# A change to a kernel

A Trainium2 kernel in raw Bass. Each change is traced through the code before it is run; then its result is given, and at the end why.

## The inputs

From the reference program:

~~~python
kernel_name = 'mk_audio_tower_d1_tok_audfeat512_r4_846b75'
~~~

The reference program's inputs, by name, type and shape:

~~~text
x: float32 [64, 125, 32]
L0_tok_W: float32 [128, 512]
L0_tok_b: float32 [128]
L0_attn_Wq: float32 [128, 128]
L0_attn_bq: float32 [128]
L0_attn_Wk: float32 [128, 128]
L0_attn_bk: float32 [128]
L0_attn_Wv: float32 [128, 128]
L0_attn_bv: float32 [128]
L0_attn_Wo: float32 [128, 128]
L0_attn_bo: float32 [128]
L0_attn_gamma: float32 [128]
L0_attn_beta: float32 [128]
L0_ffn_rc_w1: float32 [128, 128, 3]
L0_ffn_rc_b1: float32 [128]
L0_ffn_rc_w2: float32 [10, 128, 3]
L0_ffn_rc_b2: float32 [10]
L0_ffn_sh_w1: float32 [512, 128, 9]
L0_ffn_sh_b1: float32 [512]
L0_ffn_sh_w2: float32 [128, 512, 1]
L0_ffn_sh_b2: float32 [128]
L0_ffn_e_w1: float32 [10, 128, 512]
L0_ffn_e_b1: float32 [10, 512]
L0_ffn_e_w2: float32 [10, 512, 128]
L0_ffn_e_b2: float32 [10, 128]
L0_ffn_ln_g: float32 [128]
L0_ffn_ln_b: float32 [128]
~~~

## The kernel

This version passes the check below.

~~~python
from collections import namedtuple
from contextlib import ExitStack
import numpy as np
import concourse.bass as bass
from concourse import mybir
F32 = mybir.dt.float32
F32R = mybir.dt.float32r
ALU = mybir.AluOpType
ACT = mybir.ActivationFunctionType
AX = mybir.AxisListType
P = 128
B, LX, FEATS = 64, 125, 32
STRIDE, PATCH = 8, 16
T = 1 + (LX - PATCH) // STRIDE
N = B * T
NT = N // P
D = 128
KP = PATCH * FEATS // P
JX = 2 * (T - 1) + KP
H, DH = 8, 16
R = H * T
EPS = 1e-5
NEG = -1e30
E, DHID = 10, 512
HC = DHID // P
KSH, KRC = 9, 3
HALVES = [(0, 512), (512, N)]
X_PARTS = [2, 4, NT]
TILES = [range(0, 4), range(4, NT)]
TILE_RANGE = [slice(0, 4), slice(4, NT)]
G4 = 4
NG = B // G4
C_BQ, C_BK, C_BV, C_RC1 = range(4)
C_SH1 = 4
C_E1 = C_SH1 + HC
C_SH2 = C_E1 + E * HC
C_E2 = C_SH2 + 1
C_N = C_E2 + E
R_TOK, R_BO, R_GAMMA, R_BETA, R_RC2, R_LNG, R_LNB = range(7)
R_N = 7
KQ = H + 3 * DH
VCOLS = 32 + DH
HW = N // 2
FHALVES = [(0, HW), (HW, N)]
END_TILES = [range(0, HW // P), range(HW // P, NT)]
NC1 = 2
Job = namedtuple("Job", "expert chunk")
JOBS = [Job(e, c) for e in [None] + list(range(E)) for c in range(HC)]
NJ = len(JOBS)
NU = E + 1
OUT0 = 4
NHID, NTT = 5, 3
NRAW, NWE, NGB = 4, 3, 3
LAG = 4
END_LAG = LAG
ACT_TILES = 2
LX_JOB, GT_STEP = 1, 3
NET = 4
CTX_PARTS = [(0, 32), (32, 48), (48, B)]
QKV_BANK = [(4, 5), (6, 7), (0, 1)]
def last_job(e):
    return HC * (e + 2) - 1
SPLITS = {0: [(1, 0), (1, 1)], 1: [(2, 0), (2, 1)]}
for _e in range(NWE, E):
    SPLITS[last_job(_e - NWE) + LAG + 1] = [(_e, 0)]
    SPLITS[last_job(_e - NWE) + LAG + 3] = [(_e, 1)]
GATES = {last_job(_e - NGB) + END_LAG + 1: _e for _e in range(NGB, E)}
def dve_low(j):
    return j % 2 == 1
def lows(j, dve):
    return sum(dve_low(n) == dve for n in range(j + 1))
def ending(step):
    u, c = divmod(step - END_LAG, HC)
    return u if u >= 0 and c == HC - 1 else None
def conv_pieces(taps, half):
    lo, hi = FHALVES[half]
    mid = taps // 2
    out = []
    for tap in [mid] + [k for k in range(taps) if k != mid]:
        d = (tap - mid) * B
        a, b = max(lo, -d), min(hi, N - d)
        if a < b:
            out.append((tap, a, b, a + d))
    return out
def build(nc, xT, wtok, wqkvo, wrc1, wrc2, wsh1, wsh2, we1, we2, cols, rows, qmask, kmask, ident, tri, out):
    with ExitStack() as ctx:
        def sb(name, shape, dt=F32, scope=ctx):
            return scope.enter_context(nc.sbuf_tensor(name, shape, dt))
        sems = {}
        def S(name):
            if name not in sems:
                sems[name] = ctx.enter_context(nc.semaphore(name))
            return sems[name]
        xT_s = sb("xT_s", [P, 2, JX // 2, B])
        wtok_s = sb("wtok_s", [P, KP, D])
        wqkvo_s = sb("wqkvo_s", [P, 4, D])
        wrc2_s = sb("wrc2_s", [P, KRC, E])
        wrc1_s = sb("wrc1_s", [P, KRC, D])
        wrc1_h = sb("wrc1_h", [P, KRC, D], F32R)
        wrc1_l = sb("wrc1_l", [P, KRC, D], F32R)
        raw = sb("raw", [P, KSH * DHID])
        wsh1_h = sb("wsh1_h", [P, KSH, DHID], F32R)
        wsh1_l = sb("wsh1_l", [P, KSH, DHID], F32R)
        wsh2_s = sb("wsh2_s", [P, HC, D])
        wsh2_h = sb("wsh2_h", [P, HC, D], F32R)
        wsh2_l = sb("wsh2_l", [P, HC, D], F32R)
        cols_s = sb("cols_s", [P, C_N])
        hcol = sb("hcol", [P, HC])
        rows_s = sb("rows_s", [P, R_N, D])
        ident_s = sb("ident_s", [P, P])
        tri_s = sb("tri_s", [P, E, E])
        rawr = raw[:].rearrange("p (s n) -> p s n", n=KSH * DHID // NRAW)[:, :, 0:2 * DHID]
        raw9 = raw[:].rearrange("p (k n) -> p k n", k=KSH)
        h = sb("h", [P, NT, D])
        x1 = sb("x1", [P, NT, D])
        x1bo = sb("x1bo", [P, NT, D])
        hbeta = sb("hbeta", [P, NT, D])
        xnT = sb("xnT", [P, N])
        cT = sb("cT", [P, T, B])
        xh = sb("xh", [P, N], F32R)
        xl = sb("xl", [P, N], F32R)
        gatesT = cT[0:E].rearrange("e l b -> e (l b)")
        o, on, rT, h2 = x1bo, x1, xnT, h
        zT = x1bo[:].rearrange("p i d -> p (i d)")
        yt = [t[:].rearrange("p i d -> p (i d)") for t in (x1, hbeta)]
        spare = xT_s[:].rearrange("p a j b -> p (a j b)")
        cx = spare[:, 0:2 * N].rearrange("p (l k b) -> p l k b", k=2, b=B)
        x3 = spare[:, 0:NT * D].rearrange("p (i d) -> p i d", d=D)
        z = spare[:, NT * D:2 * NT * D].rearrange("p (i d) -> p i d", d=D)
        stats = sb("stats", [P, 4, NT, 6])
        mv = sb("mv", [P, 4, NT, 2])
        veps = sb("veps", [P, 4, NT])
        rstd = sb("rstd", [P, 4, NT])
        nmr = sb("nmr", [P, 4, NT])
        mhalf = sb("mhalf", [P, NT])
        b2c = sb("b2c", [P, E])
        mx = sb("mx", [R, B])
        nmx = sb("nmx", [R, B], F32R)
        ones_f = sb("ones_f", [R, B])
        ones_r = sb("ones_r", [R, B], F32R)
        qm_f = sb("qm_f", [H, R])
        km_f = sb("km_f", [H, R])
        att = ExitStack()
        QR = sb("QR", [KQ + 1, R, B], F32R, att)
        KR = sb("KR", [KQ + 1, R, B], F32R, att)
        qk = sb("qk", [P, 4, N], F32R, att)
        vT = sb("vT", [P, N], F32, att)
        VR = sb("VR", [P, VCOLS, B], F32, att)
        ET = qk[:].bitcast(F32).rearrange("p n (j r) -> p n j r", r=R)[:, :, 0:G4]
        att.close()
        ctx_rows = ExitStack()
        CR = sb("CR", [DH, R * 2, B], F32, ctx_rows)
        ctx_rows.close()
        CR4 = CR[:].rearrange("e (r k) b -> e r k b", k=2)
        WE_h = sb("WE_h", [P, NWE, 2 * DHID], F32R)
        WE_l = sb("WE_l", [P, NWE, 2 * DHID], F32R)
        Gb = sb("Gb", [P, NGB, N])
        rr = sb("rr", [P, 2, N])
        ex = sb("ex", [P, 2, N])
        tt = sb("tt", [P, NTT, N])
        hh = sb("hh", [P, NHID, 2, NC1 + HW], F32R)
        hl = sb("hl", [P, NHID, 2, NC1 + HW], F32R)
        L = sb("L", [P, NT, E])
        m1 = sb("m1", [P, NT])
        Ld = sb("Ld", [P, NT, E])
        Lx = sb("Lx", [P, NT, E])
        gt, eq = (Gb[:, k, 0:NT * E * E].rearrange("p (i e f) -> p i e f", i=NT, e=E) for k in range(2))
        rank = sb("rank", [P, NT, E])
        gates = sb("gates", [P, NT, E])
        den = sb("den", [P, NT])
        v_dram = nc.dram_tensor("v_feat", (D, N), F32, kind="Internal").ap()
        qk_dram = nc.dram_tensor("qk_feat", (4, D, N), F32, kind="Internal").ap()
        g_dram = nc.dram_tensor("gates_feat", (E, N), F32, kind="Internal").ap()
        psum = ctx.enter_context(nc.psum_tensor("psum", [P, 8, 512], F32))
        ps = [psum[:, i, :] for i in range(8)]
        block = ctx.enter_context(nc.Block())
        def halves(ap):
            return ap.rearrange("p (h n) -> p h n", h=2)
        def pre_activations(j):
            return psum[:, 2 * (j % 2):2 * (j % 2) + 2, 0:HW]
        def tiles3(ap, n):
            return ap[:, 0:n * D].rearrange("p (i d) -> p i d", d=D)
        def tile_list(t):
            return [t[:, i, :] for i in range(NT)]
        def bank_tiles(banks, groups):
            return [ps[b][:, (i - g[0]) * D:(i - g[0] + 1) * D] for b, g in zip(banks, groups) for i in g]
        h_t, x1_t, x3_t, on_t, h2_t, z_t = (tile_list(t) for t in (h, x1, x3, on, h2, z))
        o_ps = bank_tiles((0, 1), TILES)
        z_ps = bank_tiles((0, 1), END_TILES)
        def ln_tiles(n, k):
            return (END_TILES if n == 3 else TILES)[k]
        def tile_range(n, k):
            return slice(ln_tiles(n, k)[0], ln_tiles(n, k)[-1] + 1)
        def gather_chunk(queue, k, c):
            bs = slice(*CTX_PARTS[k])
            queue.dma_start(spare[c * DH:(c + 1) * DH, 0:2 * N].rearrange("p (n b) -> p n b", b=B)[:, :, bs],
                            CR[:, 2 * c * T:2 * (c + 1) * T, bs]).then_inc(S(f"c_in{k}"), 16)
        @block.sync
        def _(sp):
            for dst, src in ((qm_f, qmask), (km_f, kmask)):
                sp.dma_start(dst[:], src).then_inc(S("ld_mask"), 16)
            for k, tiles in enumerate(X_PARTS):
                a = 2 * X_PARTS[k - 1] + 1 if k else 0
                b = 2 * tiles + 1
                sp.dma_start(xT_s[:, :, a:b], xT[:, :, a:b]).then_inc(S(f"ld_x{k}"), 16)
                if k == 0:
                    sp.dma_start(wtok_s[:], wtok).then_inc(S("ld_tok"), 16)
            for dst, src in ((rows_s, rows), (ident_s, ident), (cols_s, cols), (tri_s, tri)):
                sp.dma_start(dst[:], src).then_inc(S("ld_cst"), 16)
            sp.dma_start(wqkvo_s[:], wqkvo).then_inc(S("ld_qkvo"), 16)
            for k in range(3):
                sp.dma_start(raw9[:, 3 * k:3 * k + 3, :], wsh1[:, 3 * k:3 * k + 3, :]).then_inc(S("ld_sh1"), 16)
            sp.dma_start(wsh2_s[:], wsh2).then_inc(S("ld_sh2"), 16)
            sp.dma_start(wrc1_s[:], wrc1).then_inc(S("ld_rc"), 16)
            sp.dma_start(wrc2_s[:], wrc2).then_inc(S("ld_rc"), 16)
            for low in range(2):
                for hf, (lo, hi) in enumerate(HALVES):
                    for m in range(2):
                        n = 2 * m + low
                        sp.wait_ge(S("qkl_done" if low else "qkh_done"), 2 * hf + m + 1)
                        sp.dma_start(qk_dram[n][:, lo:hi], qk[:, n, lo:hi].bitcast(F32)).then_inc(S(f"qk_out{n}"), 16)
            for dst, k, n in ((QR, 0, 0), (QR, 1, 0), (KR, 0, 2), (KR, 2, 2), (QR, 2, 1), (KR, 1, 3)):
                sp.wait_ge(S(f"qk_out{n}"), 32)
                a = H + k * DH
                sp.dma_start(dst[a:a + DH].bitcast(F32).rearrange("e (c l) b -> e c (l b)", c=H),
                             qk_dram[n].rearrange("(c e) n -> e c n", e=DH)).then_inc(S("rows_in"), 16)
            sp.wait_ge(S("v_done"), 2)
            sp.dma_start(v_dram, vT[:]).then_inc(S("v_out"), 16)
            sp.wait_ge(S("ones_done"), 1)
            sp.dma_start(KR[KQ:KQ + 1, :, :].bitcast(F32), ones_r[:].bitcast(F32)).then_inc(S("ones_in"), 16)
            sp.wait_ge(S("v_out"), 16)
            sp.wait_ge(S("pool_cst"), 3)
            for c in range(H):
                sp.dma_start(VR[c * T:(c + 1) * T, 0:DH, :],
                             v_dram[c * DH:(c + 1) * DH, :].rearrange("e (l b) -> l e b", b=B)).then_inc(S("v_in"), 16)
            for k in range(2):
                sp.wait_ge(S("nmx_done"), k + 1)
                bs = slice(k * B // 2, (k + 1) * B // 2)
                sp.dma_start(QR[KQ:KQ + 1, :, bs].bitcast(F32), nmx[:, bs].bitcast(F32)).then_inc(S(f"mrow_in{k}"), 16)
            def load_expert(e):
                if e >= NRAW:
                    sp.wait_ge(S("we_l_done"), 2 * (e - NRAW + 1))
                    sp.wait_ge(S("we_h_done"), 2 * (e - NRAW + 1))
                sp.dma_start(rawr[:, e % NRAW, 0:DHID], we1[:, e, :]).then_inc(S(f"ld_e{e % NRAW}"), 16)
                sp.dma_start(rawr[:, e % NRAW, DHID:2 * DHID], we2[:, e].rearrange("p c d -> p (c d)")).then_inc(S(f"ld_e{e % NRAW}"), 16)
            sp.wait_ge(S("sh1_split"), 1)
            for e in range(NRAW):
                load_expert(e)
            for k, (_, b1) in enumerate(CTX_PARTS):
                sp.wait_ge(S("num_done"), b1 // G4)
                sp.wait_ge(S("den_done"), b1 // G4)
                for c in range(0, H, 2 if k == len(CTX_PARTS) - 1 else 1):
                    gather_chunk(sp, k, c)
            for e in range(NRAW, E):
                load_expert(e)
            for i in range(NT):
                sp.wait_ge(S("out_done"), i + 1)
                sp.dma_start(out[:, 2 * i:2 * i + 2, :].rearrange("b t d -> t b d"), z[:, i, :]).then_inc(S("stored"), 16)
            sp.wait_ge(S("stored"), 16 * NT)
        @block.gpsimd
        def _(pool):
            pool.memset(mhalf[:], -0.5).then_inc(S("pool_cst"), 1)
            pool.memset(VR[:], 1.0).then_inc(S("pool_cst"), 1)
            pool.memset(ones_f[:], 1.0).then_inc(S("pool_cst"), 1)
            pool.wait_ge(S("pool_cst"), 3)
            def inv_std(n, k):
                pool.wait_ge(S("var_done"), 2 * n + k + 1)
                sl = tile_range(n, k)
                pool.tensor_tensor(rstd[:, n, sl], veps[:, n, sl], mhalf[:, sl], ALU.pow).then_inc(S("rstd_done"), 1)
            for k in range(2):
                inv_std(0, k)
            pool.wait_ge(S("x1_act"), 2 * ACT_TILES)
            pool.wait_ge(S("x1_dve"), NT - 2 * ACT_TILES)
            pool.wait_ge(S("ld_cst"), 16 * 4)
            pool.tensor_tensor(x1bo[:], x1[:], rows_s[:, R_BO:R_BO + 1, :].broadcast_to([P, NT, D]), ALU.add).then_inc(S("x1bo_done"), 1)
            pool.tensor_tensor(hbeta[:], h[:], rows_s[:, R_BETA:R_BETA + 1, :].broadcast_to([P, NT, D]), ALU.add).then_inc(S("hbeta_done"), 1)
            for k in range(3):
                pool.wait_ge(S("w_h_done"), k + 1)
                ins = pool.tensor_tensor(wsh1_l[:, 3 * k:3 * k + 3, :], raw9[:, 3 * k:3 * k + 3, :], wsh1_h[:, 3 * k:3 * k + 3, :], ALU.subtract)
            ins.then_inc(S("sh1_split"), 1)
            pool.wait_ge(S("w_h_done"), 5)
            pool.tensor_tensor(wsh2_l[:], wsh2_s[:], wsh2_h[:], ALU.subtract).then_inc(S("sh2_split"), 1)
            pool.tensor_tensor(wrc1_l[:], wrc1_s[:], wrc1_h[:], ALU.subtract).then_inc(S("rc_split"), 1)
            for n in (1, 2):
                for k in range(2):
                    inv_std(n, k)
            def low(j):
                pool.wait_ge(S("hh_done"), j + 1)
                pool.tensor_tensor(hl[:, j % NHID, :, NC1:], halves(tt[:, j % NTT, :]), hh[:, j % NHID, :, NC1:], ALU.subtract)\
                    .then_inc(S("hl_pool"), 1)
            def split_low(e, m):
                pool.wait_ge(S("we_h_done"), 2 * e + m + 1)
                sl = slice(m * DHID, (m + 1) * DHID)
                pool.tensor_tensor(WE_l[:, e % NWE, sl], rawr[:, e % NRAW, sl], WE_h[:, e % NWE, sl], ALU.subtract)\
                    .then_inc(S("we_l_done"), 1)
            def accumulate(u):
                pool.wait_ge(S("yt_done"), u + 1)
                if u:
                    pool.wait_ge(S("z_add"), u)
                pool.tensor_tensor(zT, zT, yt[u % 2], ALU.add).then_inc(S("z_add"), 1)
            for m in range(2):
                split_low(0, m)
            pool.wait_ge(S("z_zero"), 1)
            for step in range(NJ + END_LAG):
                if step < NJ and not dve_low(step):
                    low(step)
                for e, m in SPLITS.get(step, ()):
                    split_low(e, m)
                u = ending(step)
                if u is not None and u < NU - 1:
                    accumulate(u)
            for k in range(2):
                inv_std(3, k)
        @block.tensor
        def _(pe):
            mm = nc.tensor.matmul
            pe.wait_ge(S("ld_tok"), 16)
            for hf in range(2):
                for i in TILES[hf]:
                    for k, tiles in enumerate(X_PARTS):
                        if i == (X_PARTS[k - 1] if k else 0):
                            pe.wait_ge(S(f"ld_x{k}"), 16)
                    col = (i - TILES[hf][0]) * D
                    for k in range(KP):
                        a = 2 * i + k // 2
                        ins = mm(ps[hf][:, col:col + D], xT_s[:, k % 2, a:a + 2, :], wtok_s[:, k, :],
                                 start=(k == 0), stop=(k == KP - 1))
                ins.then_inc(S("tok_mm"), 1)
            def transposes(src, done, banks, tag):
                for hf in range(2):
                    pe.wait_ge(S(done + "_act"), ACT_TILES * (hf + 1))
                    pe.wait_ge(S(done + "_dve"), TILES[hf][-1] + 1 - ACT_TILES * (hf + 1))
                    for i in TILES[hf]:
                        col = (i - TILES[hf][0]) * P
                        ins = nc.tensor.transpose(ps[banks[hf]][:, col:col + P], src[:, i, :], ident_s[:])
                    ins.then_inc(S(tag), 1)
            pe.wait_ge(S("ld_cst"), 16 * 4)
            transposes(x1, "x1", (2, 3), "x1T_mm")
            pe.wait_ge(S("ld_qkvo"), 16)
            for n, hf in [(0, 0), (1, 0), (0, 1), (1, 1), (2, 0), (2, 1)]:
                lo, hi = HALVES[hf]
                pe.wait_ge(S("x1T_done"), hf + 1)
                mm(ps[QKV_BANK[n][hf]][:, 0:hi - lo], wqkvo_s[:, n, :], xnT[:, lo:hi], start=True, stop=True).then_inc(S("qkv_mm"), 1)
            def group(bank, st, sm, g):
                for j in range(G4):
                    b = g * G4 + j
                    q_ap, k_ap = QR[0:KQ + sm, :, b], KR[0:KQ + sm, :, b]
                    ins = mm(ps[bank][0:R, j * R:(j + 1) * R], k_ap if sm else q_ap, q_ap if sm else k_ap,
                             start=True, stop=True)
                ins.then_inc(S(st), 1)
            pe.wait_ge(S("rows_in"), 16 * 6)
            pe.wait_ge(S("mask_done"), 2)
            pe.wait_ge(S("v_done"), 2)
            for g in range(NG):
                if g >= 4:
                    pe.wait_ge(S("mx_done"), g - 3)
                group(g % 4, "s_mm", False, g)
            def context(g):
                pe.wait_ge(S("exp_done"), g + 1)
                if g >= 4:
                    pe.wait_ge(S("num_done"), g - 3)
                    pe.wait_ge(S("den_done"), g - 3)
                for j in range(G4):
                    ins = mm(ps[4 + g % 4][0:VCOLS, j * R:(j + 1) * R], VR[:, :, g * G4 + j], ET[:, g % NET, j, :],
                             start=True, stop=True)
                ins.then_inc(S("ctx_mm"), 1)
            def residual(bank, src, tiles):
                mm(ps[bank][:, 0:len(tiles) * D], ident_s[:], src[:, tiles[0]:tiles[-1] + 1, :], start=True, stop=False)
            pe.wait_ge(S("v_in"), 16 * H)
            pe.wait_ge(S("ones_in"), 16)
            pe.wait_ge(S("mx_done"), NG)
            for g in range(NG):
                pe.wait_ge(S(f"mrow_in{g * 2 // NG}"), 16)
                if g >= 4:
                    pe.wait_ge(S("exp_done"), g - 3)
                group(g % 4, "st_mm", True, g)
                if g:
                    context(g - 1)
            context(NG - 1)
            pe.wait_ge(S("x1bo_done"), 1)
            for hf in range(2):
                residual(hf, x1bo, TILES[hf])
            for hf in range(2):
                pe.wait_ge(S("c_done"), hf + 1)
                for i in TILES[hf]:
                    ins = mm(o_ps[i], cT[:, 2 * i:2 * i + 2, :].rearrange("p l b -> p (l b)"), wqkvo_s[:, 3, :],
                             start=False, stop=(i == TILES[hf][-1]))
                ins.then_inc(S("o_mm"), 1)
            transposes(x3, "x3", (2, 3), "x3T_mm")
            def three(o_ap, w_h, w_l, x_h, x_l, first, last):
                mm(o_ap, w_h, x_h, start=first, stop=False)
                mm(o_ap, w_h, x_l, start=False, stop=False)
                return mm(o_ap, w_l, x_h, start=False, stop=last)
            def conv(bank, hf, w_h, w_l, taps):
                lo, _ = FHALVES[hf]
                pieces = conv_pieces(taps, hf)
                for n, (tap, a, b, src) in enumerate(pieces):
                    ins = three(ps[bank][:, a - lo:b - lo], w_h(tap), w_l(tap), xh[:, src:src + b - a], xl[:, src:src + b - a],
                                n == 0, n == len(pieces) - 1)
                return ins
            def up(j):
                e, c = JOBS[j]
                if j >= 2:
                    pe.wait_ge(S("a2_done"), j - 1)
                if e is not None and c == 0:
                    pe.wait_ge(S("we_l_done"), 2 * e + 1)
                cs = slice(c * P, (c + 1) * P)
                for hf, (lo, hi) in enumerate(FHALVES):
                    bank = 2 * (j % 2) + hf
                    if e is None:
                        ins = conv(bank, hf, lambda k: wsh1_h[:, k, cs], lambda k: wsh1_l[:, k, cs], KSH)
                    else:
                        ins = three(ps[bank][:, 0:HW], WE_h[:, e % NWE, cs], WE_l[:, e % NWE, cs],
                                    xh[:, lo:hi], xl[:, lo:hi], True, True)
                ins.then_inc(S("up_mm"), 1)
            def down(j):
                u, c = divmod(j, HC)
                e = JOBS[j].expert
                if dve_low(j):
                    pe.wait_ge(S("hl_dve"), lows(j, True))
                else:
                    pe.wait_ge(S("hl_pool"), lows(j, False))
                if c == 0 and u == 1:
                    pe.wait_ge(S("gT_done"), 2)
                if c == 0 and u >= 2:
                    pe.wait_ge(S("yt_done"), u - 1)
                if e is not None and c == 0:
                    pe.wait_ge(S("we_l_done"), 2 * e + 2)
                if e is None:
                    a, w_h, w_l = NC1, wsh2_h[:, c, :], wsh2_l[:, c, :]
                else:
                    sl = slice(DHID + c * P, DHID + (c + 1) * P)
                    a, w_h, w_l = 0, WE_h[:, e % NWE, sl], WE_l[:, e % NWE, sl]
                for hf in range(2):
                    ins = three(ps[OUT0 + 2 * (u % 2) + hf][:, 0:NC1 + HW - a], w_h, w_l,
                                hh[:, j % NHID, hf, a:], hl[:, j % NHID, hf, a:], c == 0, c == HC - 1)
                ins.then_inc(S("down_mm"), 1)
            pe.wait_ge(S("ld_rc"), 32)
            pe.wait_ge(S("rc_split"), 1)
            for hf in range(2):
                pe.wait_ge(S("xl_done"), hf + 1)
                conv(6 + hf, hf, lambda k: wrc1_h[:, k, :], lambda k: wrc1_l[:, k, :], KRC).then_inc(S("rc1_mm"), 1)
            pe.wait_ge(S("sh1_split"), 1)
            pe.wait_ge(S("sh2_split"), 1)
            pe.wait_ge(S("z_zero"), 3)
            for step in range(NJ + LAG):
                if step < NJ:
                    up(step)
                if step == 0:
                    pe.wait_ge(S("gelu_done"), 2)
                    for i in range(NT):
                        o_ap = ps[7][:, i * E:(i + 1) * E]
                        a = i * P
                        mm(o_ap, rT[:, a:a + P], wrc2_s[:, 1, :], start=(i == 0), stop=False)
                        for tap, d in ((2, B), (0, -B)):
                            whole = 0 <= a + d and a + d + P <= N
                            if whole:
                                ins = mm(o_ap, rT[:, a + d:a + d + P], wrc2_s[:, tap, :], start=False, stop=(i == NT - 1))
                            elif d < 0:
                                ins = mm(ps[7][B:P, i * E:(i + 1) * E], rT[:, 0:B], wrc2_s[:, tap, :], start=False, stop=False)
                            else:
                                ins = mm(ps[7][0:B, i * E:(i + 1) * E], rT[:, N - B:N], wrc2_s[:, tap, :], start=False, stop=False)
                    ins.then_inc(S("L_mm"), 1)
                if step == GT_STEP:
                    pe.wait_ge(S("gates_done"), 1)
                    for hf in range(2):
                        for i in TILES[hf]:
                            col = (i - TILES[hf][0]) * P
                            ins = nc.tensor.transpose(ps[6 + hf][0:E, col:col + P], gates[:, i, :], ident_s[:])
                        ins.then_inc(S("gT_mm"), 1)
                if step >= LAG:
                    down(step - LAG)
                if step == NJ:
                    pe.wait_ge(S("a2_done"), NJ - 1)
                    for k in range(2):
                        residual(k, x3, END_TILES[k])
            for k in range(2):
                pe.wait_ge(S("z_add"), NU + k)
                for i in END_TILES[k]:
                    ins = mm(z_ps[i], zT[:, i * P:(i + 1) * P], ident_s[:], start=False, stop=(i == END_TILES[k][-1]))
                ins.then_inc(S("z_mm"), 1)
        @block.scalar
        def _(act):
            A = nc.scalar.activation
            act.wait_ge(S("ld_mask"), 32)
            A(KR[0:H], km_f[:].rearrange("h (r o) -> h r o", o=1).broadcast_to([H, R, B]), ACT.Copy).then_inc(S("mask_done"), 1)
            act.wait_ge(S("pool_cst"), 3)
            A(ones_r[:], ones_f[:], ACT.Copy).then_inc(S("ones_done"), 1)
            act.wait_ge(S("ld_cst"), 16 * 4)
            A(hcol[:], cols_s[:, C_SH1:C_SH1 + HC], ACT.Copy, scale=0.5).then_inc(S("hcol_done"), 1)
            def normalise(n, dst, src, hf, tag):
                act.wait_ge(S("nmr_done"), 2 * n + hf + 1)
                for i in TILES[hf][:None if n == 1 else ACT_TILES]:
                    A(dst[i], src[i], ACT.Identity, bias=nmr[:, n, i:i + 1], scale=rstd[:, n, i:i + 1]).then_inc(S(tag), 1)
            for hf in range(2):
                normalise(0, x1_t, h_t, hf, "x1_act")
            for hf, (lo, hi) in enumerate(HALVES):
                act.wait_ge(S("x1T_mm"), hf + 1)
                A(xnT[:, lo:hi], ps[2 + hf][:, 0:hi - lo], ACT.Copy).then_inc(S("x1T_done"), 1)
            for hf, (lo, hi) in enumerate(HALVES):
                for n in range(2):
                    act.wait_ge(S("qkv_mm"), 2 * hf + n + 1)
                    A(qk[:, 2 * n, lo:hi], ps[QKV_BANK[n][hf]][:, 0:hi - lo], ACT.Identity,
                      bias=cols_s[:, C_BQ + n:C_BQ + n + 1]).then_inc(S("qkh_done"), 1)
            for hf, (lo, hi) in enumerate(HALVES):
                act.wait_ge(S("qkv_mm"), 4 + hf + 1)
                A(vT[:, lo:hi], ps[QKV_BANK[2][hf]][:, 0:hi - lo], ACT.Identity,
                  bias=cols_s[:, C_BV:C_BV + 1]).then_inc(S("v_done"), 1)
            for k in range(3):
                act.wait_ge(S("ld_sh1"), 16 * 3)
                A(wsh1_h[:, 3 * k:3 * k + 3, :], raw9[:, 3 * k:3 * k + 3, :], ACT.Copy).then_inc(S("w_h_done"), 1)
            act.wait_ge(S("ld_sh2"), 16)
            A(wsh2_h[:], wsh2_s[:], ACT.Copy).then_inc(S("w_h_done"), 1)
            act.wait_ge(S("ld_rc"), 32)
            A(wrc1_h[:], wrc1_s[:], ACT.Copy).then_inc(S("w_h_done"), 1)
            def denominators(g):
                act.wait_ge(S("ctx_mm"), g + 1)
                A(CR4[:, :, 1, g * G4:(g + 1) * G4].rearrange("e r b -> e b r"),
                  ps[4 + g % 4][32:VCOLS, 0:G4 * R].rearrange("e (b r) -> e b r", b=G4), ACT.Copy).then_inc(S("den_done"), 1)
            act.wait_ge(S("ET_zero"), 1)
            for g in range(NG):
                act.wait_ge(S("st_mm"), g + 1)
                if g >= NET:
                    act.wait_ge(S("ctx_mm"), g - NET + 1)
                A(ET[0:R, g % NET], ps[g % 4][0:R, 0:G4 * R].rearrange("p (j r) -> p j r", j=G4), ACT.Exp,
                  scale=float(DH) ** -0.5).then_inc(S("exp_done"), 1)
                if g:
                    denominators(g - 1)
            denominators(NG - 1)
            def split_high(e, m):
                act.wait_ge(S(f"ld_e{e % NRAW}"), 32 * (e // NRAW + 1))
                if e >= NWE:
                    act.wait_ge(S("down_mm"), last_job(e - NWE) + 1)
                sl = slice(m * DHID, (m + 1) * DHID)
                A(WE_h[:, e % NWE, sl], rawr[:, e % NRAW, sl], ACT.Copy).then_inc(S("we_h_done"), 1)
            def load_gates(e):
                act.dma_start(Gb[:, e % NGB, :], g_dram[e:e + 1, :].broadcast_to([P, N])).then_inc(S(f"Gb_in{e % NGB}"), 16)
            act.wait_ge(S("num_done"), NG)
            act.wait_ge(S("den_done"), NG)
            for c in range(1, H, 2):
                gather_chunk(act, len(CTX_PARTS) - 1, c)
            act.wait_ge(S("c_done"), 2)
            for m in range(2):
                split_high(0, m)
            for hf in range(2):
                normalise(1, on_t, o_ps, hf, "on_done")
            for hf in range(2):
                normalise(2, x3_t, h2_t, hf, "x3_act")
            for hf, (lo, hi) in enumerate(HALVES):
                act.wait_ge(S("x3T_mm"), hf + 1)
                A(xh[:, lo:hi], ps[2 + hf][:, 0:hi - lo], ACT.Copy).then_inc(S("xh_done"), 1)
            for hf, (lo, hi) in enumerate(FHALVES):
                act.wait_ge(S("rc1_mm"), hf + 1)
                A(rT[:, lo:hi], ps[6 + hf][:, 0:HW], ACT.Gelu, bias=cols_s[:, C_RC1:C_RC1 + 1]).then_inc(S("gelu_done"), 1)
            for j, (e, c) in enumerate(JOBS):
                shared = e is None
                bias = hcol[:, c:c + 1] if shared else cols_s[:, C_E1 + e * HC + c:C_E1 + e * HC + c + 1]
                act.wait_ge(S("up_mm"), j + 1)
                if j >= 2:
                    act.wait_ge(S("tt_done"), j - 1)
                A(halves(rr[:, j % 2, :]), pre_activations(j), ACT.Identity if shared else ACT.Relu, bias=bias,
                  scale=0.5 if shared else 1.0).then_inc(S("a1_done"), 1)
                A(halves(ex[:, j % 2, :]), pre_activations(j), ACT.Tanh if shared else ACT.Exp, bias=bias,
                  scale=0.5 if shared else 1.0).then_inc(S("a2_done"), 1)
                if j == LX_JOB:
                    act.wait_ge(S("Ld_done"), 1)
                    A(Lx[:], Ld[:], ACT.Exp).then_inc(S("Lx_done"), 1)
                if j == GT_STEP + 1:
                    act.wait_ge(S("gT_done"), 2)
                    act.dma_start(g_dram, gatesT).then_inc(S("g_out"), 16)
                if j == GT_STEP + 2:
                    act.wait_ge(S("g_out"), 16)
                    for e in range(NGB):
                        load_gates(e)
                for e, m in SPLITS.get(j, ()):
                    split_high(e, m)
                if j in GATES:
                    act.wait_ge(S("yt_done"), GATES[j] - NGB + 2)
                    load_gates(GATES[j])
        @block.vector
        def _(dve):
            V = nc.vector
            chain = [0]
            def link(ins):
                chain[0] += 1
                ins.then_inc(S("dve_chain"), 1)
                dve.wait_ge(S("dve_chain"), chain[0])
            def bc(row):
                return rows_s[:, row:row + 1, :]
            def ln_stats(n, src, hf):
                for i in ln_tiles(n, hf):
                    ins = V.bn_stats(stats[:, n, i, :], src[i])
                link(ins)
                for i in ln_tiles(n, hf):
                    ins = V.bn_aggr(mv[:, n, i, :], stats[:, n, i, :])
                link(ins)
                sl = tile_range(n, hf)
                V.tensor_scalar(veps[:, n, sl], mv[:, n, sl, 1], EPS, None, ALU.add).then_inc(S("var_done"), 1)
            def ln_bias(n, hf):
                dve.wait_ge(S("rstd_done"), 2 * n + hf + 1)
                sl = TILE_RANGE[hf]
                V.scalar_tensor_tensor(nmr[:, n, sl], mv[:, n, sl, 0], -1.0, rstd[:, n, sl], ALU.mult, ALU.mult)\
                    .then_inc(S("nmr_done"), 1)
            def normalise(n, dst, src, hf, tag):
                for i in ln_tiles(n, hf)[ACT_TILES:]:
                    V.tensor_scalar(dst[i], src[i], mv[:, n, i, 0:1], rstd[:, n, i:i + 1], ALU.subtract, ALU.mult)\
                        .then_inc(S(tag), 1)
            def ln_affine(n, dst, tmp, src, gain, shift, hf, tag):
                for i in ln_tiles(n, hf):
                    ins = V.scalar_tensor_tensor(tmp[i], src[i], mv[:, n, i, 0:1], rows_s[:, gain, :],
                                                 ALU.subtract, ALU.mult)
                link(ins)
                for i in ln_tiles(n, hf):
                    V.scalar_tensor_tensor(dst[i], tmp[i], rstd[:, n, i:i + 1], shift[i],
                                           ALU.mult, ALU.add).then_inc(S(tag), 1)
            dve.wait_ge(S("ld_mask"), 32)
            V.tensor_copy(QR[0:H], qm_f[:].rearrange("h (r o) -> h r o", o=1).broadcast_to([H, R, B])).then_inc(S("mask_done"), 1)
            dve.wait_ge(S("ld_cst"), 16 * 4)
            for hf in range(2):
                dve.wait_ge(S("tok_mm"), hf + 1)
                n = len(TILES[hf])
                i0 = TILES[hf][0]
                link(V.tensor_tensor(h[:, i0:i0 + n, :], tiles3(ps[hf], n), bc(R_TOK).broadcast_to([P, n, D]), ALU.add))
                ln_stats(0, h_t, hf)
            for hf in range(2):
                ln_bias(0, hf)
                normalise(0, x1_t, h_t, hf, "x1_dve")
            for hf, (lo, hi) in enumerate(HALVES):
                for n in range(2):
                    dve.wait_ge(S("qkh_done"), 2 * hf + n + 1)
                    V.scalar_tensor_tensor(qk[:, 2 * n + 1, lo:hi], ps[QKV_BANK[n][hf]][:, 0:hi - lo],
                                           cols_s[:, C_BQ + n:C_BQ + n + 1], qk[:, 2 * n, lo:hi], ALU.add, ALU.subtract)\
                        .then_inc(S("qkl_done"), 1)
            for n in range(4):
                dve.wait_ge(S(f"qk_out{n}"), 32)
            V.memset(ET[96:P], 0.0).then_inc(S("ET_zero"), 1)
            for g in range(NG):
                dve.wait_ge(S("s_mm"), g + 1)
                V.tensor_reduce(mx[:, g * G4:(g + 1) * G4], ps[g % 4][0:R, 0:G4 * R].rearrange("p (j s) -> p j s", j=G4),
                                AX.X, ALU.max).then_inc(S("mx_done"), 1)
                if (g + 1) % (NG // 2) == 0:
                    k = g // (NG // 2)
                    bs = slice(k * B // 2, (k + 1) * B // 2)
                    dve.wait_ge(S("mx_done"), g + 1)
                    V.tensor_scalar(nmx[:, bs], mx[:, bs], -1.0, None, ALU.mult).then_inc(S("nmx_done"), 1)
            def invert(k, hf):
                sl = TILE_RANGE[hf]
                den = cx[:, 2 * sl.start:2 * sl.stop, 1, slice(*CTX_PARTS[k])]
                return V.reciprocal(den, den)
            for g in range(NG):
                dve.wait_ge(S("ctx_mm"), g + 1)
                V.tensor_copy(CR4[:, :, 0, g * G4:(g + 1) * G4].rearrange("e r b -> e b r"),
                              ps[4 + g % 4][0:DH, 0:G4 * R].rearrange("e (b r) -> e b r", b=G4)).then_inc(S("num_done"), 1)
                if g == NG - 3:
                    dve.wait_ge(S("c_in0"), 16 * H)
                    invert(0, 0)
                if g == NG - 2:
                    invert(0, 1)
            for k in range(1, len(CTX_PARTS)):
                dve.wait_ge(S(f"c_in{k}"), 16 * H)
                if k < len(CTX_PARTS) - 1:
                    for hf in range(2):
                        invert(k, hf)
            for hf in range(2):
                link(invert(len(CTX_PARTS) - 1, hf))
                pos = slice(2 * TILES[hf][0], 2 * TILES[hf][-1] + 2)
                V.tensor_tensor(cT[:, pos, :], cx[:, pos, 0, :], cx[:, pos, 1, :], ALU.mult).then_inc(S("c_done"), 1)
            for hf in range(2):
                dve.wait_ge(S("o_mm"), hf + 1)
                ln_stats(1, o_ps, hf)
            for hf in range(2):
                ln_bias(1, hf)
            dve.wait_ge(S("hbeta_done"), 1)
            for hf in range(2):
                dve.wait_ge(S("on_done"), TILES[hf][-1] + 1)
                sl = TILE_RANGE[hf]
                link(V.tensor_tensor(on[:, sl, :], on[:, sl, :], bc(R_GAMMA).broadcast_to([P, len(TILES[hf]), D]), ALU.mult))
                link(V.tensor_tensor(h2[:, sl, :], on[:, sl, :], hbeta[:, sl, :], ALU.add))
                ln_stats(2, h2_t, hf)
            for hf in range(2):
                ln_bias(2, hf)
                normalise(2, x3_t, h2_t, hf, "x3_dve")
            for hf, (lo, hi) in enumerate(HALVES):
                dve.wait_ge(S("xh_done"), hf + 1)
                V.tensor_tensor(xl[:, lo:hi], ps[2 + hf][:, 0:hi - lo], xh[:, lo:hi], ALU.subtract).then_inc(S("xl_done"), 1)
            def router_a():
                dve.wait_ge(S("L_mm"), 1)
                link(V.tensor_tensor(L[:], ps[7][:, 0:NT * E].rearrange("p (i e) -> p i e", e=E),
                                     rows_s[:, R_RC2:R_RC2 + 1, 0:E].broadcast_to([P, NT, E]), ALU.add))
                link(V.tensor_reduce(m1[:], L[:], AX.X, ALU.max))
                V.tensor_tensor(Ld[:], L[:], m1[:].rearrange("p (i o) -> p i o", o=1).broadcast_to([P, NT, E]),
                                ALU.subtract).then_inc(S("Ld_done"), 1)
            def router_b():
                other = L[:].rearrange("p i (o f) -> p i o f", o=1).broadcast_to([P, NT, E, E])
                mine = L[:].rearrange("p i (e o) -> p i e o", o=1).broadcast_to([P, NT, E, E])
                V.tensor_tensor(gt, other, mine, ALU.is_gt)
                link(V.tensor_tensor(eq, other, mine, ALU.is_equal))
                link(V.tensor_tensor(eq, eq, tri_s[:].rearrange("p (o e) f -> p o e f", o=1).broadcast_to([P, NT, E, E]),
                                     ALU.mult))
                link(V.tensor_tensor(gt, gt, eq, ALU.add))
                link(V.tensor_reduce(rank[:], gt, AX.X, ALU.add))
                dve.wait_ge(S("Lx_done"), 1)
                link(V.scalar_tensor_tensor(gates[:], rank[:], 1.5, Lx[:], ALU.is_lt, ALU.mult))
                link(V.tensor_reduce(den[:], gates[:], AX.X, ALU.add))
                link(V.reciprocal(den[:], den[:]))
                V.tensor_tensor(gates[:], gates[:], den[:].rearrange("p (i o) -> p i o", o=1).broadcast_to([P, NT, E]),
                                ALU.mult).then_inc(S("gates_done"), 1)
            def activate(j):
                shared = JOBS[j].expert is None
                dve.wait_ge(S("a2_done"), j + 1)
                if j >= NTT and dve_low(j - NTT):
                    dve.wait_ge(S("hl_dve"), lows(j - NTT, True))
                if j >= NTT and not dve_low(j - NTT):
                    dve.wait_ge(S("hl_pool"), lows(j - NTT, False))
                V.scalar_tensor_tensor(tt[:, j % NTT, :], ex[:, j % 2, :], 1.0, rr[:, j % 2, :],
                                       ALU.add if shared else ALU.min, ALU.mult if shared else ALU.add)\
                    .then_inc(S("tt_done"), 1)
            def high(j):
                dve.wait_ge(S("tt_done"), j + 1)
                if j >= NHID:
                    dve.wait_ge(S("down_mm"), j - NHID + 1)
                V.tensor_copy(hh[:, j % NHID, :, NC1:], halves(tt[:, j % NTT, :])).then_inc(S("hh_done"), 1)
            def low(j):
                dve.wait_ge(S("hh_done"), j + 1)
                V.tensor_tensor(hl[:, j % NHID, :, NC1:], halves(tt[:, j % NTT, :]), hh[:, j % NHID, :, NC1:], ALU.subtract)\
                    .then_inc(S("hl_dve"), 1)
            def unit_end(u):
                dve.wait_ge(S("down_mm"), (u + 1) * HC)
                if u >= 2:
                    dve.wait_ge(S("z_add"), u - 1)
                bank = psum[:, OUT0 + 2 * (u % 2):OUT0 + 2 * (u % 2) + 2, :]
                if u == 0:
                    V.tensor_scalar(halves(yt[0]), bank[:, :, 0:HW], cols_s[:, C_SH2:C_SH2 + 1], None, ALU.add)\
                        .then_inc(S("yt_done"), 1)
                    return
                e = u - 1
                link(V.tensor_tensor(b2c[:, e:e + 1], bank[:, 0, 0:1], cols_s[:, C_E2 + e:C_E2 + e + 1], ALU.add))
                dve.wait_ge(S(f"Gb_in{e % NGB}"), 16 * (e // NGB + 1))
                for part in [slice(0, 2)] if u < NU - 1 else [slice(0, 1), slice(1, 2)]:
                    y = halves(yt[u % 2])[:, part, :]
                    ins = V.scalar_tensor_tensor(y, bank[:, part, NC1:NC1 + HW], b2c[:, e:e + 1],
                                                 halves(Gb[:, e % NGB, :])[:, part, :], ALU.add, ALU.mult)
                    if u < NU - 1:
                        ins.then_inc(S("yt_done"), 1)
                    else:
                        link(ins)
                        dve.wait_ge(S("z_add"), NU - 1)
                        V.tensor_tensor(halves(zT)[:, part, :], halves(zT)[:, part, :], y, ALU.add).then_inc(S("z_add"), 1)
            V.memset(zT, 0.0).then_inc(S("z_zero"), 1)
            V.memset(hh[:, :, :, 0:NC1].bitcast(F32), -1.0).then_inc(S("z_zero"), 1)
            V.memset(hl[:, :, :, 0:NC1].bitcast(F32), 0.0).then_inc(S("z_zero"), 1)
            for step in range(NJ + END_LAG):
                if step < NJ:
                    activate(step)
                if 1 <= step <= NJ and dve_low(step - 1):
                    low(step - 1)
                if step < NJ:
                    high(step)
                if step == LX_JOB - 1:
                    router_a()
                if step == LX_JOB:
                    router_b()
                if step == 0:
                    link(V.tensor_tensor(h2[:], h2[:], bc(R_LNB).broadcast_to([P, NT, D]), ALU.add))
                if step == GT_STEP:
                    for hf, (lo, hi) in enumerate(HALVES):
                        dve.wait_ge(S("gT_mm"), hf + 1)
                        V.tensor_copy(gatesT[:, lo:hi], ps[6 + hf][0:E, 0:hi - lo]).then_inc(S("gT_done"), 1)
                if ending(step) is not None:
                    unit_end(ending(step))
            for k in range(2):
                dve.wait_ge(S("z_mm"), k + 1)
                ln_stats(3, z_ps, k)
            for k in range(2):
                dve.wait_ge(S("rstd_done"), 6 + k + 1)
                ln_affine(3, z_t, x1_t, z_ps, R_LNG, h2_t, k, "out_done")
def shape_constants():
    c, l = np.divmod(np.arange(R), T)
    head = (l * H + c) // T
    same = (np.arange(H)[:, None] == head[None, :]).astype(np.float32)
    q, k = same, np.where(same > 0, 0.0, NEG).astype(np.float32)
    tri = np.ascontiguousarray(np.broadcast_to(np.tril(np.ones((E, E), np.float32), -1), (P, E, E)))
    return q, k, np.eye(P, dtype=np.float32), tri
def kernel(**inputs):
    import numpy as _np
    import concourse.bacc as _bacc
    from concourse import mybir as _mybir
    from concourse.bass_utils import run_bass_kernel_spmd as _run
    a = {k: _np.asarray(v) for k, v in inputs.items()}
    f = lambda n: a["L0_ffn_" + n]
    at = lambda n: a["L0_attn_" + n]
    colv = _np.zeros((P, C_N), _np.float32)
    for n, name in ((C_BQ, "bq"), (C_BK, "bk"), (C_BV, "bv")):
        colv[:, n] = at(name)
    colv[:, C_RC1] = f("rc_b1")
    colv[:, C_SH2] = f("sh_b2")
    colv[:, C_E2:] = f("e_b2").T
    colv[:, C_SH1:C_E1] = f("sh_b1").reshape(HC, P).T
    colv[:, C_E1:C_SH2] = f("e_b1").reshape(E * HC, P).T
    rc2 = _np.zeros(D, _np.float32)
    rc2[:E] = f("rc_b2")
    rowv = _np.stack([a["L0_tok_b"], at("bo"), at("gamma"), at("beta"), rc2, f("ln_g"), f("ln_b")])
    qmask, kmask, ident, tri = shape_constants()
    laid = {
        "xT": a["x"].reshape(B, LX * FEATS)[:, :JX * P].reshape(B, JX // 2, 2, P).transpose(3, 2, 1, 0),
        "wtok": a["L0_tok_W"].T.reshape(KP, P, D).transpose(1, 0, 2),
        "wqkvo": _np.stack([at("Wq").T, at("Wk").T, at("Wv").T, at("Wo").T], axis=1),
        "wrc1": f("rc_w1").transpose(1, 2, 0),
        "wrc2": f("rc_w2").transpose(1, 2, 0),
        "wsh1": f("sh_w1").transpose(1, 2, 0),
        "wsh2": f("sh_w2")[:, :, 0].T.reshape(HC, P, D).transpose(1, 0, 2),
        "we1": f("e_w1").transpose(1, 0, 2),
        "we2": f("e_w2").reshape(E, HC, P, D).transpose(2, 0, 1, 3),
        "cols": colv,
        "rows": _np.broadcast_to(rowv[None], (P, R_N, D)),
        "qmask": qmask, "kmask": kmask, "ident": ident, "tri": tri,
    }
    nc = _bacc.Bacc("TRN2", target_bir_lowering=False, num_devices=1)
    arrays, args = {}, []
    for name, v in laid.items():
        v = _np.ascontiguousarray(v)
        arrays[name] = v
        args.append(nc.dram_tensor(name, v.shape, _mybir.dt.from_np(v.dtype), kind="ExternalInput").ap())
    args.append(nc.dram_tensor("out", (B, T, D), F32, kind="ExternalOutput").ap())
    build(nc, *args)
    r = _run(nc, [arrays], core_ids=[0])
    return r.results[0]["out"]
~~~

## The check

Each version is built for the chip and then run in the instruction-level simulator with its race detector on. The run must end, and the outputs must be finite and agree with the reference within bounds. A version can fail by a data race, a semaphore race, a deadlock, NaN or inf, wrong values, a read of memory that it has not written, or a refusal by the build. The simulator fills memory that was never written with NaN and refuses most reads of bytes that still belong to an earlier tile.

## Change 1, to the kernel above

~~~diff
--- before.py
+++ after.py
@@ -304,7 +304,7 @@
             for step in range(NJ + END_LAG):
                 if step < NJ and not dve_low(step):
                     low(step)
-                for e, m in SPLITS.get(step, ()):
+                for e, m in SPLITS.get(step + 1, ()):
                     split_low(e, m)
                 u = ending(step)
                 if u is not None and u < NU - 1:
~~~

### Trace

1. There is one hunk, in the `pool` block's step loop: `SPLITS.get(step, ())` becomes `SPLITS.get(step + 1, ())`. It moves the pool's `split_low(e, m)` calls. Touched: `WE_l`, reads of `rawr` and `WE_h`, waits on `we_h_done`, increments of `we_l_done`. The scalar block still uses `SPLITS.get(j, ())`.

2. The table. HC = 4, NWE = 3, LAG = 4, and `last_job(e)` = 4(e+2)-1. `SPLITS[0]` = (1,0),(1,1) and `SPLITS[1]` = (2,0),(2,1). Expert 3 uses keys 12 and 14, expert 4 uses 16 and 18, and so on to expert 9 at 36 and 38. NJ = 44, so the loop covers steps 0..47.

3. Pool trips with the new index:
   - Step 0 does `low(0)`, then key 1: experts (2,0),(2,1).
   - Step 11 takes key 12: (3,0). Step 13 takes key 14: (3,1).
   - Step 35 takes key 36 and step 37 takes key 38, the last one.
   - Key 0 would need step = -1, which `range(NJ + END_LAG)` never gives.

   Is expert 1 split anywhere else? The preamble is `for m in range(2): split_low(0, m)`, expert 0 only. No other line writes `WE_l`, so `WE_l[:, 1, :]` is not filled for expert 1.

4. Does the pool get through step 0? `split_low(2, 0)` waits `we_h_done` >= 5 and `split_low(2, 1)` waits 6. The scalar block gives 2 before the jobs, (1,0),(1,1) at j = 0 for 4, and (2,0),(2,1) at j = 1 for 6. Job 1 needs `up(1)`, a shared job with no `we_l_done` wait, and `tt_done` is not needed before j = 2. The pool therefore continues, with `we_l_done` = 4.

5. Does tensor's wait protect expert 1? JOBS[8] is expert 1, chunk 0. `up(8)` waits `we_l_done` >= 2*1+1 = 3. The semaphore holds 4, but the third and fourth increments came from expert 2. The wait passes, and `three(...)` reads `WE_l[:, 1, 0:128]` on all 128 partitions. Expert 0's jobs 4..7 need 1 and 2, which are correctly met, so step 8 is reached.

6. What lies in those bytes? `att.close()` and `ctx_rows.close()` release their space before `WE_h` and `WE_l` are allocated.
   - With the stack reused, base X first holds `QR`: R*B*4 = 112*64*4 = 28672 bytes on KQ+1 = 57 partitions.
   - `CR` takes 57344 bytes from X on 16 partitions.
   - `WE_h` takes 3*1024*4 = 12288 bytes from X, and `WE_l` takes X+12288..X+24576. Its slot 1 is X+16384..X+20480.
   - That range lies inside old `QR`: partitions 0..56 hold leftovers of `QR` or `CR`, and partitions 57..127 were written by nobody.

   So the stationary operand of the `w_l` matmul at `up(8)` mixes another tensor's stale data with NaN fill. The Trainium skill's TensorE page describes the stationary operand as loaded from SBUF into the array before the product, so these bytes do enter it.

7. Does the run end if that read is let through? Before step 12, `we_l_done` = 4. JOBS[12] is expert 2, chunk 0, and `up(12)` waits for 5. The fifth increment is `split_low(3, 0)` at pool step 11, waiting `we_h_done` >= 7. The scalar block gives the seventh in `split_high(3, 0)` at j = 12, after waiting `up_mm` >= 13, which `up(12)` itself gives. That is a cycle: tensor, scalar and pool stop. A deadlock is therefore certain too, four jobs later. `down(8)` needs 4 and does not block.

8. Other places.
   - Could moving (2,·) earlier race with the raw loads? `split_low(2, m)` reads raw slot 2 after `we_h_done` 5 or 6, which follows `ld_e2`; the reload for expert 6 waits both semaphores at 6. That closes.
   - Does `WE_h[:, 1]` stay ordered? Increment 3 of `we_l_done` follows `we_h_done` >= 5, after expert 1's two high halves (3 and 4). That closes.
   - Is there a semaphore race? Only the pool increments `we_l_done`, one wait after another, so the count is deterministic but means the wrong expert.

9. Weighing. Two faults hold on every schedule: the read of unwritten `WE_l` slot 1 at job 8, and the cycle at job 12. The read is met first, in bytes never written on partitions 57..127 and left by an earlier tensor below them. If the simulator carried the NaN onward without stopping, the hang at job 12 would be what shows. The forecast is a failure by the read of unwritten memory, with the deadlock as the close alternative.

Verdict before the run: it reads memory that it has not written, or goes out of bounds (chance of passing: 2 in 100).

### Result

The version read memory that it had not written, or went out of bounds.

~~~text
RuntimeError: Attempt to read data for sbuf tensor WE_l (id: 52) accessed memory that's potentially conflicting with
  - QR (line 88, 
~~~

## Trying a fix

Step 3 found it: key 0 is never looked up, so expert 1 has no low half. Steps 5 and 6 tie this to the message's `WE_l` and `QR`: `up(8)` likely made the refused read of slot 1. The message is cut after line 88.

~~~diff
--- before.py
+++ after.py
@@ -302,4 +302,6 @@
                 split_low(0, m)
             pool.wait_ge(S("z_zero"), 1)
+            for e, m in SPLITS.get(0, ()):
+                split_low(e, m)
             for step in range(NJ + END_LAG):
                 if step < NJ and not dve_low(step):
~~~

Key 0 now runs before the loop, so `we_l_done` again counts experts in order and `up(12)` finds 6 where it needs 5. The new risk is a pool stall: `low(0)` waits behind scalar job 0, and `split_low(3, 0)` at step 11 behind scalar job 12. Job 0 needs no pool result from the loop, and job 12 needs only `low(8)` and earlier lows from it, so no cycle appears; later keys repeat that pattern. Chance of passing: 94 in 100.

The patched version passed the check.

The pass confirms that expert 1's two missing halves were the fault, and that moving the later keys a trip earlier holds in the simulator; the patched version was not run on a chip. The patch cures the fault and keeps the change. `low(0)` already waited, through `hh_done`, for the two activations of scalar job 0; it now also waits for expert 1's high and low halves. The forecast's "job 12 needs only `low(8)`" overstates: its `tt_done` wait and `down(7)` reach back only to `low(6)`. It also leaves out one pool result from the loop: `up(12)` waits for the fifth increment of `we_l_done`, which `split_low(2, 0)` now gives at pool step 0, before the pool reaches `split_low(3, 0)`.

## Why change 1 failed

The rule comes from the code: a wait on `we_l_done` counts increments and does not know the expert, so the pool has to split experts in the order in which tensor uses them, omitting none. Before the change `SPLITS.get(step, ())` used key 0 at step 0, so increments 3 and 4 were expert 1's. On a chip (not run), expert 1's `w_l` product would take leftovers, and tensor would then hang at `up(12)`.

The trace in hindsight. The forecast was right. Step 3 decided it, by finding that key 0 is never requested; step 5 added that the third increment belongs to expert 2.

Step 6's base X assumes that the allocator reuses released space in stack order, which is not printed; the message supports the overlap with `QR` but gives no addresses. It does not show whether NaN on partitions 57 to 127 played a part.

The second fault, the cycle at `up(12)`, was never reached in a run. The patched version lacks it, since expert 2's halves are increments 5 and 6 there and come before the wait for `split_high(3, 0)`.

To carry over. When a lookup index into a schedule table is shifted in one engine's loop, check which keys the loop no longer requests, and whether a counted semaphore still stands for the item its waiter reads.
